# Sparse expert pair pipeline: hidden-transpose and down-projection stages each scheduled one pair later

A Trainium2 kernel in raw Bass, reviewed for correctness before it was run.

## The reference

~~~python
import numpy as np
import jax
import jax.numpy as jnp
def _softmax(x, axis=-1):
    return jax.nn.softmax(x, axis=axis)
def _gelu(x):
    return jax.nn.gelu(x, approximate=True)
def _silu(x):
    return jax.nn.silu(x)
def _sigmoid(x):
    return jax.nn.sigmoid(x)
def _layernorm(x, axis=-1, eps=1e-05):
    m = jnp.mean(x, axis=axis, keepdims=True)
    v = jnp.var(x, axis=axis, keepdims=True)
    return (x - m) / jnp.sqrt(v + eps)
def _scatter_add(tgt, idx, src, axis=0):
    return tgt.at[idx].add(src)
def _segment_sum(src, seg, n):
    return jax.ops.segment_sum(src, seg, n)
kernel_name = 'mk_seq_postln_d2_jaxref_r8_8f329f'
def setup_inputs(seed: int=0):
    np.random.seed(seed)
    _w = jnp.asarray
    def _L0_attn_setup():
        import jax, jax.numpy as jnp
        import numpy as np
        B, N, E, H = (1, 512, 256, 16)
        D = E // H
        DEGREE = 4
        LN_EPS = 1e-05
        ROPE_BASE = 10000.0
        def rope_cos_sin(n, d):
            inv_freq = 1.0 / ROPE_BASE ** (jnp.arange(0, d, 2, dtype=jnp.float32) / d)
            t = jnp.arange(n, dtype=jnp.float32)[:, None] * inv_freq[None, :]
            return (jnp.cos(t), jnp.sin(t))
        def apply_rope(x, cos, sin):
            x1, x2 = jnp.split(x, 2, axis=-1)
            c = cos[None, :, None, :]
            s = sin[None, :, None, :]
            return jnp.concatenate([x1 * c - x2 * s, x1 * s + x2 * c], axis=-1)
        def layernorm(x, scale, bias, eps=LN_EPS):
            m = jnp.mean(x, axis=-1, keepdims=True)
            v = jnp.var(x, axis=-1, keepdims=True)
            return (x - m) * jax.lax.rsqrt(v + eps) * scale + bias
        def polynomial_attention(q, k, v, degree, is_causal):
            a = jnp.einsum('bhnd,bhmd->bhnm', q, k) ** degree
            if is_causal:
                a = jnp.tril(a)
            denom = jnp.sum(a, axis=-1, keepdims=True)
            return jnp.einsum('bhnm,bhmd->bhnd', a / denom, v)
        key = jax.random.key(seed)
        k0, k1, k2 = jax.random.split(key, 3)
        x = jax.random.normal(k0, (B, N, E), dtype=jnp.float32)
        w_qkv = jax.random.normal(k1, (E, 3 * E), dtype=jnp.float32) * (1.0 / np.sqrt(E))
        w_out = jax.random.normal(k2, (E, E), dtype=jnp.float32) * (1.0 / np.sqrt(E))
        ln_scale = jnp.ones((D,), dtype=jnp.float32)
        ln_bias = jnp.zeros((D,), dtype=jnp.float32)
        return {'x': x, 'w_qkv': w_qkv, 'w_out': w_out, 'ln_scale': ln_scale, 'ln_bias': ln_bias}
    _L0_attn_in = _L0_attn_setup()
    def _L0_ffn_setup():
        import jax, jax.numpy as jnp
        import numpy as np
        B, S, D, FF, E = (4, 256, 256, 1024, 2)
        key = jax.random.key(seed)
        k0, k1, k2, k3, k4 = jax.random.split(key, 5)
        s = 0.02
        return {'hidden_states': jax.random.normal(k0, (B, S, D), jnp.float32), 'gate_w': jax.random.normal(k1, (E, D), jnp.float32) * s, 'w_gate': jax.random.normal(k2, (E, FF, D), jnp.float32) * s, 'w_up': jax.random.normal(k3, (E, FF, D), jnp.float32) * s, 'w_down': jax.random.normal(k4, (E, D, FF), jnp.float32) * s}
    _L0_ffn_in = _L0_ffn_setup()
    def _L1_attn_setup():
        import jax, jax.numpy as jnp
        import numpy as np
        import math
        FRAME_SIZE = 72
        GAMMA = 0.5
        NUM_HEADS = 32
        def rotate_half(x):
            x1, x2 = jnp.split(x, 2, axis=-1)
            return jnp.concatenate([-x2, x1], axis=-1)
        def apply_rope(x, freqs):
            return x * jnp.cos(freqs) + rotate_half(x) * jnp.sin(freqs)
        def rope_freqs(length, dim):
            theta = 10000.0 ** (-jnp.arange(0, dim, 2, dtype=jnp.float32) / dim)
            f = jnp.arange(length, dtype=jnp.float32)[:, None] * theta[None, :]
            return jnp.concatenate([f, f], axis=-1)
        key = jax.random.key(seed)
        ks = jax.random.split(key, 9)
        B, T, C = (2, 256, 256)
        s = 0.02
        return {'hidden_states': jax.random.normal(ks[0], (B, T, C), jnp.float32), 'Wq': jax.random.normal(ks[1], (C, C), jnp.float32) * s, 'bq': jnp.zeros((C,), jnp.float32), 'Wk': jax.random.normal(ks[2], (C, C), jnp.float32) * s, 'bk': jnp.zeros((C,), jnp.float32), 'Wv': jax.random.normal(ks[3], (C, C), jnp.float32) * s, 'bv': jnp.zeros((C,), jnp.float32), 'Wo': jax.random.normal(ks[4], (C, C), jnp.float32) * s, 'bo': jnp.zeros((C,), jnp.float32)}
    _L1_attn_in = _L1_attn_setup()
    def _L1_ffn_setup():
        import jax, jax.numpy as jnp
        import numpy as np
        HID = 256
        N_EXP = 32
        F_EXP = 96
        TOP_K = 6
        F_SH = 192
        B, S = (1, 128)
        key = jax.random.key(seed)
        ks = jax.random.split(key, 8)
        s = 0.02
        return {'hidden_states': jax.random.normal(ks[0], (B, S, HID), dtype=jnp.float32), 'gate_w': jax.random.normal(ks[1], (HID, N_EXP), dtype=jnp.float32) * s, 'wg': jax.random.normal(ks[2], (N_EXP, HID, F_EXP), dtype=jnp.float32) * s, 'wu': jax.random.normal(ks[3], (N_EXP, HID, F_EXP), dtype=jnp.float32) * s, 'wd': jax.random.normal(ks[4], (N_EXP, F_EXP, HID), dtype=jnp.float32) * s, 'sg': jax.random.normal(ks[5], (HID, F_SH), dtype=jnp.float32) * s, 'su': jax.random.normal(ks[6], (HID, F_SH), dtype=jnp.float32) * s, 'sd': jax.random.normal(ks[7], (F_SH, HID), dtype=jnp.float32) * s}
    _L1_ffn_in = _L1_ffn_setup()
    _d = {'L0_attn_x': _L0_attn_in['x'], 'L0_attn_w_qkv': _L0_attn_in['w_qkv'], 'L0_attn_w_out': _L0_attn_in['w_out'], 'L0_attn_ln_scale': _L0_attn_in['ln_scale'], 'L0_attn_ln_bias': _L0_attn_in['ln_bias'], 'L0_ffn_gate_w': _L0_ffn_in['gate_w'], 'L0_ffn_w_gate': _L0_ffn_in['w_gate'], 'L0_ffn_w_up': _L0_ffn_in['w_up'], 'L0_ffn_w_down': _L0_ffn_in['w_down'], 'L1_attn_Wq': _L1_attn_in['Wq'], 'L1_attn_bq': _L1_attn_in['bq'], 'L1_attn_Wk': _L1_attn_in['Wk'], 'L1_attn_bk': _L1_attn_in['bk'], 'L1_attn_Wv': _L1_attn_in['Wv'], 'L1_attn_bv': _L1_attn_in['bv'], 'L1_attn_Wo': _L1_attn_in['Wo'], 'L1_attn_bo': _L1_attn_in['bo'], 'L1_ffn_gate_w': _L1_ffn_in['gate_w'], 'L1_ffn_wg': _L1_ffn_in['wg'], 'L1_ffn_wu': _L1_ffn_in['wu'], 'L1_ffn_wd': _L1_ffn_in['wd'], 'L1_ffn_sg': _L1_ffn_in['sg'], 'L1_ffn_su': _L1_ffn_in['su'], 'L1_ffn_sd': _L1_ffn_in['sd']}
    _x0 = _d['L0_attn_x']
    _d['L0_attn_x'] = jax.random.normal(jax.random.fold_in(jax.random.key(seed), 1), (2, 1024, 256), dtype=_x0.dtype)
    del _x0
    return _d
def reference(L0_attn_x, L0_attn_w_qkv, L0_attn_w_out, L0_attn_ln_scale, L0_attn_ln_bias, L0_ffn_gate_w, L0_ffn_w_gate, L0_ffn_w_up, L0_ffn_w_down, L1_attn_Wq, L1_attn_bq, L1_attn_Wk, L1_attn_bk, L1_attn_Wv, L1_attn_bv, L1_attn_Wo, L1_attn_bo, L1_ffn_gate_w, L1_ffn_wg, L1_ffn_wu, L1_ffn_wd, L1_ffn_sg, L1_ffn_su, L1_ffn_sd):
    def _L0_attn_ref(x, w_qkv, w_out, ln_scale, ln_bias):
        import jax, jax.numpy as jnp
        import numpy as np
        B, N, E, H = (1, 512, 256, 16)
        D = E // H
        DEGREE = 4
        LN_EPS = 1e-05
        ROPE_BASE = 10000.0
        def rope_cos_sin(n, d):
            inv_freq = 1.0 / ROPE_BASE ** (jnp.arange(0, d, 2, dtype=jnp.float32) / d)
            t = jnp.arange(n, dtype=jnp.float32)[:, None] * inv_freq[None, :]
            return (jnp.cos(t), jnp.sin(t))
        def apply_rope(x, cos, sin):
            x1, x2 = jnp.split(x, 2, axis=-1)
            c = cos[None, :, None, :]
            s = sin[None, :, None, :]
            return jnp.concatenate([x1 * c - x2 * s, x1 * s + x2 * c], axis=-1)
        def layernorm(x, scale, bias, eps=LN_EPS):
            m = jnp.mean(x, axis=-1, keepdims=True)
            v = jnp.var(x, axis=-1, keepdims=True)
            return (x - m) * jax.lax.rsqrt(v + eps) * scale + bias
        def polynomial_attention(q, k, v, degree, is_causal):
            a = jnp.einsum('bhnd,bhmd->bhnm', q, k) ** degree
            if is_causal:
                a = jnp.tril(a)
            denom = jnp.sum(a, axis=-1, keepdims=True)
            return jnp.einsum('bhnm,bhmd->bhnd', a / denom, v)
        b, n, e = x.shape
        proj = x @ w_qkv
        q, k, v = jnp.split(proj, 3, axis=-1)
        q = q.reshape(b, n, H, D)
        k = k.reshape(b, n, H, D)
        v = v.reshape(b, n, H, D)
        cos, sin = rope_cos_sin(n, D)
        q = apply_rope(q, cos, sin)
        k = apply_rope(k, cos, sin)
        q = q.transpose(0, 2, 1, 3)
        k = k.transpose(0, 2, 1, 3)
        v = v.transpose(0, 2, 1, 3)
        q = layernorm(q, ln_scale, ln_bias)
        k = layernorm(k, ln_scale, ln_bias)
        out = polynomial_attention(q, k, v, DEGREE, True)
        out = out.transpose(0, 2, 1, 3).reshape(b, n, e)
        out = out @ w_out
        return out
    def _L0_ffn_ref(hidden_states, gate_w, w_gate, w_up, w_down):
        import jax, jax.numpy as jnp
        import numpy as np
        B, S, D, FF, E = (4, 256, 256, 1024, 2)
        b, s, d = hidden_states.shape
        x = hidden_states.reshape(-1, d)
        logits = x @ gate_w.T
        probs = jax.nn.softmax(logits.astype(jnp.float32), axis=-1)
        sel = jnp.argmax(probs, axis=-1)
        top_w = jnp.take_along_axis(probs, sel[:, None], axis=-1)
        onehot = jax.nn.one_hot(sel, gate_w.shape[0], dtype=x.dtype)
        g = jnp.einsum('td,efd->etf', x, w_gate)
        u = jnp.einsum('td,efd->etf', x, w_up)
        h = jax.nn.silu(g) * u
        y = jnp.einsum('etf,edf->etd', h, w_down)
        out = jnp.einsum('etd,te->td', y, onehot * top_w)
        return out.reshape(b, s, d)
    def _L1_attn_ref(hidden_states, Wq, bq, Wk, bk, Wv, bv, Wo, bo):
        import jax, jax.numpy as jnp
        import numpy as np
        import math
        FRAME_SIZE = 72
        GAMMA = 0.5
        NUM_HEADS = 32
        def rotate_half(x):
            x1, x2 = jnp.split(x, 2, axis=-1)
            return jnp.concatenate([-x2, x1], axis=-1)
        def apply_rope(x, freqs):
            return x * jnp.cos(freqs) + rotate_half(x) * jnp.sin(freqs)
        def rope_freqs(length, dim):
            theta = 10000.0 ** (-jnp.arange(0, dim, 2, dtype=jnp.float32) / dim)
            f = jnp.arange(length, dtype=jnp.float32)[:, None] * theta[None, :]
            return jnp.concatenate([f, f], axis=-1)
        B, T, C = hidden_states.shape
        H = NUM_HEADS
        dh = C // H
        def split_heads(x):
            return x.reshape(B, T, H, dh).transpose(0, 2, 1, 3)
        q = split_heads(hidden_states @ Wq.T + bq)
        k = split_heads(hidden_states @ Wk.T + bk)
        v = split_heads(hidden_states @ Wv.T + bv)
        freqs_abs = rope_freqs(T, dh)[None, None]
        q = apply_rope(q, freqs_abs)
        k = apply_rope(k, freqs_abs)
        temporal_ids = jnp.floor((jnp.arange(T) // FRAME_SIZE).astype(jnp.float32) * GAMMA).astype(jnp.int32)
        n_temp = int(math.floor((T - 1) // FRAME_SIZE * GAMMA)) + 1
        freqs_temp = rope_freqs(n_temp, dh)[temporal_ids][None, None]
        q = apply_rope(q, freqs_temp)
        k = apply_rope(k, freqs_temp)
        scores = jnp.einsum('bhqd,bhkd->bhqk', q, k) / math.sqrt(dh)
        causal = jnp.tril(jnp.ones((T, T), dtype=bool))
        scores = jnp.where(causal[None, None], scores, -jnp.inf)
        weights = jax.nn.softmax(scores, axis=-1)
        out = jnp.einsum('bhqk,bhkd->bhqd', weights, v)
        out = out.transpose(0, 2, 1, 3).reshape(B, T, H * dh)
        return out @ Wo.T + bo
    def _L1_ffn_ref(hidden_states, gate_w, wg, wu, wd, sg, su, sd):
        import jax, jax.numpy as jnp
        import numpy as np
        HID = 256
        N_EXP = 32
        F_EXP = 96
        TOP_K = 6
        F_SH = 192
        B, S = (1, 128)
        orig_shape = hidden_states.shape
        x = hidden_states.reshape(-1, HID)
        scores = jax.nn.sigmoid(x @ gate_w)
        topk_w, topk_i = jax.lax.top_k(scores, TOP_K)
        topk_w = topk_w / (jnp.sum(topk_w, axis=-1, keepdims=True) + 1e-20)
        combine = jnp.sum(jax.nn.one_hot(topk_i, N_EXP, dtype=topk_w.dtype) * topk_w[..., None], axis=1)
        g = jnp.einsum('td,edf->tef', x, wg)
        u = jnp.einsum('td,edf->tef', x, wu)
        act = jax.nn.silu(g) * u
        routed = jnp.einsum('tef,efd,te->td', act, wd, combine)
        routed = routed.reshape(orig_shape)
        shared = jax.nn.silu(hidden_states @ sg) * (hidden_states @ su) @ sd
        return routed + shared
    x = L0_attn_x
    x = _layernorm(x + _L0_attn_ref(x, L0_attn_w_qkv, L0_attn_w_out, L0_attn_ln_scale, L0_attn_ln_bias), axis=-1)
    x = _layernorm(x + _L0_ffn_ref(x, L0_ffn_gate_w, L0_ffn_w_gate, L0_ffn_w_up, L0_ffn_w_down), axis=-1)
    x = _layernorm(x + _L1_attn_ref(x, L1_attn_Wq, L1_attn_bq, L1_attn_Wk, L1_attn_bk, L1_attn_Wv, L1_attn_bv, L1_attn_Wo, L1_attn_bo), axis=-1)
    x = _layernorm(x + _L1_ffn_ref(x, L1_ffn_gate_w, L1_ffn_wg, L1_ffn_wu, L1_ffn_wd, L1_ffn_sg, L1_ffn_su, L1_ffn_sd), axis=-1)
    return x
_drawn_inputs = setup_inputs
def setup_inputs(seed=0):
    import zlib
    import numpy as np
    out = dict(_drawn_inputs(seed))
    spreads = {'L0_attn_ln_scale': (1.0, 0.2),
     'L0_attn_ln_bias': (0.0, 0.281),
     'L1_attn_bq': (0.0, 0.8),
     'L1_attn_bk': (0.0, 0.8),
     'L1_attn_bv': (0.0, 0.1),
     'L1_attn_bo': (0.0, 0.1)}
    factors = {'L0_ffn_gate_w': 3.898,
     'L0_ffn_w_gate': 2.885,
     'L0_ffn_w_up': 2.851,
     'L0_ffn_w_down': 2.853,
     'L1_attn_Wq': 8.0,
     'L1_attn_Wk': 8.0,
     'L1_attn_Wv': 4.342,
     'L1_ffn_gate_w': 8.0,
     'L1_ffn_wg': 8.0,
     'L1_ffn_wu': 8.0,
     'L1_ffn_wd': 8.0,
     'L1_ffn_sg': 3.927,
     'L1_ffn_su': 3.859,
     'L1_ffn_sd': 3.86}
    for name, (base, spread) in spreads.items():
        noise = np.random.default_rng([zlib.crc32(name.encode()), seed]).standard_normal(out[name].shape)
        drawn = base * np.exp(spread * noise) if base else spread * noise
        out[name] = jnp.asarray(drawn.astype(out[name].dtype))
    for name, factor in factors.items():
        out[name] = (out[name] * factor).astype(out[name].dtype)
    return out
~~~

## The kernel before

This version passed the check below.

Parts that the change does not touch are left out, as marked.

~~~python
from contextlib import ExitStack
from itertools import count, zip_longest
import numpy as np
import concourse.bass as bass
from concourse import mybir
F32 = mybir.dt.float32
F32R = mybir.dt.float32r
BF16 = mybir.dt.bfloat16
I32 = mybir.dt.int32
ALU = mybir.AluOpType
ACT = mybir.ActivationFunctionType
X_AXIS = mybir.AxisListType.X
XY_AXES = mybir.AxisListType.XY
P = 128
BATCH, SEQ, CH = 2, 1024, 256
TILES = SEQ // P
HALF = TILES // 2
ALL_TILES = BATCH * TILES
KB = CH // P
BANK = 512
QCH = 512
EPS = 1e-5
ROOT_STEPS = ("product", "square", "less", "first", "product 2", "square 2", "less 2", "times 2", "plus 2", "root")
FIRST_ROOT = 0x5F1FFFF9
ROOT_A, ROOT_B = 0.703952253, 2.38924456
ROOT_SCALE = (0.375 * ROOT_A) ** -2
WEIGHTS_AHEAD = 2
MANY, WIDTH, SHARED = 32, 96, 192
GATED = 2 * WIDTH
PER_EXPERT = KB * GATED + CH
ROTATING = 6
TOP_K = 6
SLOTS = SEQ + P
SORTED_TILES = SLOTS // P
GROUP = 3
ROW = CH + 2 * MANY
MANY_TILES = BATCH * SEQ * TOP_K // P + MANY
PAIRS = MANY_TILES // 2
SURE_PAIRS = -((MANY * (P - 1) - SEQ * TOP_K) // P) // 2
FIRST_PAIRS = (SEQ * TOP_K // P + MANY) // 2
FIRST_ROW = MANY_TILES * P
PE_ADDS = (8, 10, 12, 14)
IDLE_PRODUCTS = 48
SHARED_BLOCKS = (("gate", "up"), ("gate",))
HALF_ROWS = slice(P // 2, P)
KEPT_BUSY = (8, 9, 10, 11, 12, 13, 14, 15)
PARTS = ((0, 0, TILES), (1, 0, HALF), (1, HALF, HALF))
MASKED = -1e30
EXP_SHIFT = -24.0
TURNED_ON_POOL = (4, 5)
DMA = 16
# ... lines 52 to 130 left out
class SortedExperts:
    KEPT = (
# ... lines 133 to 164 left out
class SparseExperts:
    KEPT = (
# ... lines 167 to 218 left out
MAX_PLANS = {
# ... lines 220 to 229 left out
FIRST_PLANS, LATER_PLANS = (3, 0, 1), (8, 9, 4, 5, 6, 7)
WITHOUT_MAXIMA = (6, 12)
PLAN_OF_STEP = (3, 0, 1, 8, 9, None, 4, 5, 6, 7)
MAX_BANK = 4
# ... lines 234 to 236 left out
FIRST_STEPS = ((0, 0), (0, 1), (0, 2), (1, 0), (1, 4), (1, 1), (1, 5), (1, 2), (1, 6), (1, 3))
RAISED_ON_ACT = ((1, 1, 2), (1, 2, 2), (1, 3, 0))
MIXED_STEPS = ((0, 0), (1, 0), (0, 1), (0, 2), (1, 1), (1, 4), (1, 5), (1, 2), (1, 6), (1, 3))
CUT_PLACES = (((2.5, 3, 3.5, 4, 5, 7.5), (4.5, 5, 7.6, 7.7, 8, 9.9)), ((0, 1, 2, 2.0, 4, 6.5), (4, 4.5, 6.6, 6.7, 7.5, 9.5)))
# ... lines 241 to 266 left out
def build_program(nc, ins, out):
    ctx = ExitStack()
    with ctx:
        def sb(name, shape, dt=F32, stack=ctx):
            return stack.enter_context(nc.sbuf_tensor(name, shape, dt))
        def signal(name, engine, step=1):
            return Signal(ctx.enter_context(nc.semaphore(name)), engine, step)
        psum = ctx.enter_context(nc.psum_tensor("psum", [P, 8 * BANK], F32))
# ... lines 275 to 319 left out
        sorted_x, sorted_y = ([nc.dram_tensor(f"{name}_{b}", (SLOTS, CH), F32, kind="Internal").ap() for b in range(BATCH)]
                              for name in ("sorted_x", "sorted_y"))
        many_x = nc.dram_tensor("many_x", (MANY_TILES * P, ROW), F32, kind="Internal").ap()
        results = nc.dram_tensor("results", (FIRST_ROW + BATCH * SEQ * TOP_K, CH), F32, kind="Internal").ap()
# ... lines 324 to 371 left out
        def walk(work_of):
# ... lines 373 to 438 left out
            def plan_attention(A, start, late=(), during=None, tail=(), amid=None):
                tail = list(tail)
                L, poly = A.layer, not A.softmax
                HG = A.group
# ... lines 443 to 1620 left out
            def shared_down(c, j):
                if j == 0:
                    out_at[c] = s_outs.take()
                b_slot = shared_at[c, j][0]
                done = mark(downed, ml, "shared", c, j)
                s_bufs.give(b_slot, done)
                do("shared_down", c=c, j=j, b_slot=b_slot, out_free=out_at[c][1])
            def shared_add(c, start):
                s_outs.give(0, mark(added, ml, "shared", c))
                do("shared_add", c=c, ready=x_ready[c], free=start)
            def take_pair():
                middle["pair"] = pairs.take()
                return middle["pair"][0] * 1024, middle["pair"][1]
            def give_pair(done):
                pairs.give(middle["pair"][0], done)
            def scatter_some(n):
                for part in to_scatter[0:n]:
                    part()
                del to_scatter[0:n]
            def amid_last():
                route = middle["route"]
                shared_gates(0, 1)
                shared_mult(0, 1)
                route["logits"](take_pair, give_pair)
                yield
                route["by_token"](take_pair, give_pair)
                route["score"]()
                yield
                s_outs.give(0, *singles.free[2], *o_free[0])
                route["pick"]()
                yield
                route["rank"](take_pair, give_pair)
                route["slots"]()
                to_scatter.extend(route["scatter_singly"])
                scatter_some(2)
                yield
            def plan_sparse(start, unwound, norms):
                route1, route = middle["route"], plan_many_route(2, M.x_turned[1], lambda: unwound)
                for n in range(4, 8):
                    bring_experts(n, unwound)
                moments, root, scale = norms
                s_banks.free.append(pairs.free[1])
                s_banks.n, s_banks.at = 2, 1
                pairs.n, pairs.at = 1, 0
                shared_down(0, 0)
                scatter_some(2)
                shared_down(0, 1)
                scatter_some(2)
                moments()
                root()
                scale()
                route1["go_on"]()
                shared_add(0, start)
                for part in route["turn"]:
                    part(take_pair, give_pair)
                scatter_some(2)
                route["logits"](take_pair, give_pair)
                scatter_some(2)
                route["by_token"](take_pair, give_pair)
                shared_gates(1, 0)
                scatter_some(2)
                route["score"]()
                shared_mult(1, 0)
                route["pick"]()
                route["rank"](take_pair, give_pair)
                scatter_some(2)
                shared_gates(1, 1)
                scatter_some(2)
                shared_down(1, 0)
                scatter_some(2)
                route["slots"]()
                to_scatter.extend(route["scatter_singly"])
                shared_mult(1, 1)
                for p in range(4):
                    bring_pair(p, ((hidden, ml, "shared", 1, 1, "gate"),))
                shared_gates(2, 0)
                scatter_some(2)
                shared_down(1, 1)
                scatter_some(2)
                route["experts"](take_pair, give_pair)
                shared_add(1, start)
                shared_mult(2, 0)
                steps = [(c, j) for c in range(ALL_TILES // 4) for j in range(2)]
                for n in range(5, len(steps) + 1):
                    if n < len(steps):
                        shared_gates(*steps[n])
                        scatter_some(3)
                    shared_down(*steps[n - 1])
                    scatter_some(3)
                    if steps[n - 1][1]:
                        shared_add(steps[n - 1][0], start)
                    if n < len(steps):
                        shared_mult(*steps[n])
                scatter_some(len(to_scatter))
                xt_bank, xt_ring, gate_bank, hid_ring = Ring(2), Ring(3), Ring(2), Ring(2)
                ht_bank, ht_ring, y_bank, y_ring = Ring(2), Ring(2), Ring(2), Ring(10)
                chosen_ring, row_ring = Ring(6), Ring(12)
                for ring in (xt_ring, hid_ring, ht_ring, y_ring, chosen_ring, row_ring):
                    for slot in range(ring.n):
                        ring.give(slot, *start)
                for slot in range(2):
                    xt_bank.give(slot, *pairs.free[0])
                    gate_bank.give(slot, *s_banks.free[1])
                ht_bank.give(0, *s_banks.free[0])
                ht_bank.give(1, *s_outs.free[0])
                y_bank.give(0, *s_banks.free[0])
                y_bank.give(1, *s_outs.free[0])
                xt_at, hid_at, ht_at, chosen_at, row_at = {}, {}, {}, {}, {}
                last_landed = {}
                def turn_pair(p):
                    slot, arrived = pair_at[p]
                    bank, bank_free = xt_bank.take()
                    x_slot, x_free = xt_ring.take()
                    chosen_slot, chosen_free = chosen_ring.take()
                    row_slot, row_free = row_ring.take()
                    gone = mark(turned, "pair", p)
                    done = mark(act_copied, ml, "pair", p)
                    mark(routed, ml, "pair", p, "same")
                    picked = mark(routed, ml, "pair", p, "picked")
                    chosen_at[p] = (chosen_slot, mark(routed, ml, "pair", p, "chosen"))
                    row_at[p] = (row_slot, mark(routed, ml, "pair", p, "row"))
                    pair_ring.give(slot, gone, picked)
                    xt_bank.give(bank, done)
                    xt_at[p] = (x_slot, done)
                    do("turn_pair", p=p, slot=slot, arrived=arrived, bank=bank, bank_free=bank_free, x_slot=x_slot, free=x_free,
                       chosen_slot=chosen_slot, chosen_free=chosen_free, row_slot=row_slot, row_free=row_free)
                def gates(p):
                    x_slot, x_done = xt_at[p]
                    bank, bank_free = gate_bank.take()
                    h_slot, h_free = hid_ring.take()
                    gone = mark(hidden, ml, p)
                    xt_ring.give(x_slot, gone)
                    mark(silued, ml, p)
                    done = mark(multiplied, ml, p)
                    gate_bank.give(bank, done)
                    hid_at[p] = (h_slot, done)
                    do("pair_gates", p=p, x_slot=x_slot, x_done=x_done, bank=bank, bank_free=bank_free, h_slot=h_slot,
                       h_free=h_free)
                def turn_pair_hidden(p):
                    h_slot, ready = hid_at[p]
                    bank, bank_free = ht_bank.take()
                    slot, free = ht_ring.take()
                    gone = mark(turned, "pair hidden", p)
                    hid_ring.give(h_slot, gone)
                    done = mark(dve_cut, "pair hidden", p)
                    ht_bank.give(bank, done)
                    ht_at[p] = (slot, done)
                    do("turn_pair_hidden", p=p, h_slot=h_slot, ready=ready, bank=bank, bank_free=bank_free, slot=slot, free=free)
                def pair_down(p):
                    slot, ready = ht_at[p]
                    bank, bank_free = y_bank.take()
                    y_slot, y_free = y_ring.take()
                    chosen_slot, chosen_done = chosen_at[p]
                    row_slot, row_done = row_at[p]
                    gone = mark(downed, ml, p)
                    ht_ring.give(slot, gone)
                    done = mark(act_copied, ml, "y", p)
                    y_bank.give(bank, done)
                    chosen_ring.give(chosen_slot, done, row_done)
                    for n in range(2):
                        last_landed[y_slot] = landed[y_slot].event(p, n)
                    y_ring.give(y_slot, last_landed[y_slot])
                    row_ring.give(row_slot, last_landed[y_slot])
                    do("pair_down", p=p, slot=slot, ready=ready, bank=bank, bank_free=bank_free, y_slot=y_slot, y_free=y_free,
                       chosen_slot=chosen_slot, chosen_done=chosen_done, row_slot=row_slot, row_done=row_done)
                    if p == FIRST_PAIRS - 1:
                        landed_first[:] = last_landed.values()
                landed_first, back_ring, back_at = [], Ring(2), {}
                for slot in range(2):
                    back_ring.give(slot, (hidden, ml, "shared", ALL_TILES // 4 - 1, 1, "gate"))
                def bring_back(t, free):
                    slot, slot_free = back_ring.take() if t < TILES else (2 + t - TILES, ())
                    back_at[t] = (slot, back_in[slot].event(t))
                    do("bring_back", t=t, slot=slot, free=(*free, *slot_free))
                def add_back(t):
                    slot, arrived = back_at[t]
                    on_pe = t in PE_ADDS
                    if not on_pe:
                        for what in ("three", "two", "one"):
                            mark(added, ml, what, t)
                    done = mark(added, ml, "whole", t)
                    if t < TILES:
                        back_ring.give(slot, done)
                    x_ready[t // 4] = (done,)
                    do("add_back", t=t, slot=slot, arrived=arrived, on_pe=on_pe)
                def sum_back(t):
                    slot, arrived = back_at[t]
                    mark(downed, ml, "results", t)
                    do("sum_back", t=t, slot=slot, arrived=arrived, free=((act_copied, ml, "y", PAIRS - 1),))
                def store(c):
                    do("store", c=c, ready=x_ready[c])
                    stored.event(c)
                def finish(c):
                    for part in plan_norm(c):
                        part()
                    store(c)
                turn_pair(0)
                turn_pair(1)
                for p in range(PAIRS):
                    gates(p)
                    if p >= 1:
                        turn_pair_hidden(p - 1)
                    if p + 4 < PAIRS:
                        bring_pair(p + 4)
                    if p + 2 < PAIRS:
                        turn_pair(p + 2)
                    if p >= 2:
                        pair_down(p - 2)
                    t, third = divmod(p - FIRST_PAIRS - 4, 3)
                    if 0 <= t < TILES - 2:
                        if third == 0:
                            bring_back(t, landed_first)
                        elif third == 2:
                            add_back(t)
                    if (t, third) == (4, 0):
                        moments, root, scale = plan_norm(0)
                        moments()
                        root()
                    elif (t, third) == (4, 1):
                        scale()
                    elif (t, third) == (5, 0):
                        store(0)
                for t in range(TILES - 2, TILES):
                    bring_back(t, landed_first)
                turn_pair_hidden(PAIRS - 1)
                pair_down(PAIRS - 2)
                pair_down(PAIRS - 1)
                all_in = (*last_landed.values(), (downed, ml, PAIRS - 1))
                for t in range(TILES, ALL_TILES):
                    bring_back(t, all_in)
                do("idle_products")
                for t in PE_ADDS:
                    sum_back(t)
                for c in range(1, ALL_TILES // 4):
                    tiles = range(max(4 * c, TILES - 2), 4 * c + 4)
                    for t in sorted(tiles, key=lambda t: t in PE_ADDS):
                        add_back(t)
                    finish(c)
            x_ready[0] = (loading("x0"),)
            mark(dve_set, "masks")
            for c in range(1, ALL_TILES // 4):
                x_ready[c] = (loading(f"x{c}"),)
            do("begin")
            plan_weights_in(attention0)
            free, _, norms = plan_attention(attention0, (), during=during_attention)
            free, late, w_ready, tail = plan_sorted(free, norms)
            second_start[0] = free
            free, unwound, norms = plan_second_attention(attention1, free, late, w_ready, during_second, tail, amid_last)
            plan_sparse(free, unwound, norms)
        def scored_view(A, c, step, h0, p_slot, slot):
            w = key_steps(c)[step][1]
            view = pair_of_banks(slot).rearrange("p (h n) -> p h n", h=2)[:, :, 0:w]
            return view, A.probs[:, p_slot, h0:h0 + 2, 0:w]
        S, M = sorted0, sparse1
        sl, ml = S.layer, M.layer
        restart = S.zero.rearrange("p (e t) -> p e t", e=MANY)
        PIECES = [(name, half, e) for half in range(2) for name in ("gate", "up", "down") for e in range(2)]
        def piece_view(i, flat):
            return flat.rearrange("p (k n) -> p k n", k=4 if PIECES[i][0] == "down" else KB)
        def beside(c):
            return x[:, 4 * c:4 * c + 4, :] if c < 2 else M.seed[:, c - 2]
        def which_of(p, first, later):
            return (first if p < SURE_PAIRS else later)[:, 2 * p:2 * p + 2]
        def piece_part(i, part):
            name, half, e = PIECES[i]
            return S.parts[name, half][:, e, :, part, :]
        block = ctx.enter_context(nc.Block())
        walk({})
        @block.sync
        def _(sync):
            q = Queue(sync)
            def load(name, dst, src):
                sync.dma_start(dst, src).then_inc(loaded[name].by(), DMA)
            def load_x(c):
                load(f"x{c}", x[:, 4 * c:4 * c + 4, :], x_dram[:, 4 * c:4 * c + 4, :])
            def begin():
                load("ident", ident[:], ins["ident"])
                load_x(0)
                load("later", later, ins["later"])
            def attention_weights(A, free):
                L = A.layer
                for e in free:
                    q.wait_ge(*e)
                load(f"wqkv{L}", stage[:, 0:KB * 3 * CH].rearrange("p (k n) -> p k n", k=KB),
                     ins[f"wqkv{L}"].rearrange("(k p) n -> p k n", p=P))
                load(f"wo{L}", stage[:, KB * 3 * CH:KB * 4 * CH].rearrange("p (k n) -> p k n", k=KB),
                     ins[f"wo{L}"].rearrange("(k p) n -> p k n", p=P))
                if L == 0:
                    load_x(1)
            def attention_setup(A, start):
                L = A.layer
                for e in start:
                    q.wait_ge(*e)
                load(f"cos{L}", A.cos[:], ins[f"cos{L}"])
                load(f"sin{L}", A.sin[:], ins[f"sin{L}"])
                if not A.softmax:
                    load("qk_scale", A.qk_scale[:], ins["ln_scale"].partition_broadcast(P))
                    load("qk_bias", A.qk_bias[:], ins["ln_bias"].partition_broadcast(P))
            def bias_setup():
                load_x(2)
                load_x(3)
                for r in range(2):
                    load(f"bias{r}", bias[r:r + 1, :], ins["bias"].rearrange("(a n) -> a n", a=1))
                load("pick", pick[:], ins["pick"])
            def many_setup(start):
                for e in start:
                    q.wait_ge(*e)
                load(f"gw{ml}", M.gw[:], ins["router1"].rearrange("(k p) n -> p k n", p=P))
            def bring_experts(n, free):
                for e in free:
                    q.wait_ge(*e)
                sync.dma_start(M.w[:, MANY - 4 * n - 4:MANY - 4 * n, :], ins["sparse"][:, MANY - 4 * n - 4:MANY - 4 * n, :]
                               ).then_inc(experts_in[n].by(), DMA)
            def bring_pair(p, slot, free):
                q.wait_ge(scattered[0], "many", TILES * TOP_K - 1)
                if p >= SURE_PAIRS:
                    q.wait_ge(scattered[1], "many", TILES * TOP_K - 1)
                for e in free:
                    q.wait_ge(*e)
                sync.dma_start(M.xs[:, slot, :, :], many_x[2 * p * P:(2 * p + 2) * P, :].rearrange("(t p) c -> p t c", p=P)
                               ).then_inc(pair_in[slot].by(p), DMA)
            def bring_shared(free):
                for e in free:
                    q.wait_ge(*e)
                for name in ("gate", "up", "down"):
                    load(f"shared_{name}", M.shared[name][:], ins[f"shared_{name}"].rearrange("(k p) n -> p k n", p=P))
            def bring_back(t, slot, free):
                for e in free:
                    q.wait_ge(*e)
                n = P * TOP_K
                sync.dma_start(M.back[slot], results[FIRST_ROW + t * n:FIRST_ROW + (t + 1) * n, :].rearrange("(p k) c -> p k c", k=TOP_K)
                               ).then_inc(back_in[slot].by(t), DMA)
            def sorted_setup():
                load(f"gw{sl}", S.gw[:], ins["router0"].rearrange("(k p) n -> p k n", p=P))
                q.wait_ge(pool_set, "sorted", sl)
                for b in range(BATCH):
                    sync.dma_start(sorted_x[b].rearrange("(t p) c -> p t c", p=P),
                                   S.zero.unsqueeze(1).to_broadcast([P, SORTED_TILES, CH])
                                   ).then_inc(cleared.by(b), DMA)
                half = MANY_TILES // 2
                for n in range(2):
                    sync.dma_start(many_x[n * half * P:(n + 1) * half * P, :].rearrange("(t p) c -> p t c", p=P),
                                   S.blank[:].unsqueeze(1).to_broadcast([P, half, ROW])
                                   ).then_inc(cleared.by(BATCH + n), DMA)
            def bring_piece(i, slot, free):
                name, half, e = PIECES[i]
                for w in free:
                    q.wait_ge(*w)
                if name == "down":
                    f0 = (2 * e + half) * 512
                    src = ins["down0"][f0:f0 + 512, :].rearrange("(j p) n -> p j n", p=P)
                else:
                    f0 = (2 * e + half) * 512
                    src = ins[f"{name}0"][:, f0:f0 + 512].rearrange("(k p) n -> p k n", p=P)
                sync.dma_start(piece_view(i, stage[:, slot * 1024:(slot + 1) * 1024]), src
                               ).then_inc(piece_in[slot].by(i), DMA)
            def bring_sorted(b, g, slot, free):
                q.wait_ge(scattered[b], TILES - 1)
                for w in free:
                    q.wait_ge(*w)
                first = g * GROUP * P
                sync.dma_start(S.xs[slot][:], sorted_x[b][first:first + GROUP * P, :].rearrange("(t p) c -> p t c", p=P)
                               ).then_inc(sorted_in[slot].by(b, g), DMA)
            def sorted_down(b, i, out, **_):
                if out is None:
                    return
                slot, _ = out
                q.wait_ge(added, sl, "y", b, i)
                sync.dma_start(sorted_y[b][i * P:(i + 1) * P, :], S.y[:, slot, :]).then_inc(y_stored[slot].by(b, i), DMA)
            def store(c, ready):
                for e in ready:
                    q.wait_ge(*e)
                sync.dma_start(out_dram[:, 4 * c:4 * c + 4, :], x[:, 4 * c:4 * c + 4, :]).then_inc(stored.by(c), DMA)
            walk(dict(begin=begin, attention_weights=attention_weights, attention_setup=attention_setup,
                     bias_setup=bias_setup, store=store, sorted_setup=sorted_setup, many_setup=many_setup,
                     bring_experts=bring_experts, bring_pair=bring_pair, bring_shared=bring_shared, bring_back=bring_back,
                     bring_piece=bring_piece, bring_sorted=bring_sorted, sorted_down=sorted_down))
            q.wait_ge(stored, ALL_TILES // 4 - 1)
        @block.tensor
        def _(pe):
            q = Queue(pe)
            scored_max = [None, None]
            def transposes(dst, tiles):
                for i, tile in enumerate(tiles):
                    inst = pe.transpose(dst[:, i * P:(i + 1) * P], tile, ident[:])
                return inst
            def to_channels(name, tiles, ready, slot, slot_free, **_):
                q.wait_ge(*ident_in)
                for e in (*ready, *slot_free):
                    q.wait_ge(*e)
                transposes(pair_of_banks(slot), [tile[:, k:k + P] for k in range(0, tiles[0].shape[1], P) for tile in tiles]
                           ).then_inc(turned.by(*name), 1)
            def project(A, b, t, slot, slot_free, xt_done, w_ready, **_):
                cols = slice(t * P, (t + 1) * P)
                base = slot * 1024
                q.wait_ge(*xt_done)
                q.wait_ge(*w_ready)
                for e in slot_free:
                    q.wait_ge(*e)
                for k in range(KB):
                    for a, w in ((A.xt_hi, A.w_hi), (A.xt_hi, A.w_lo), (A.xt_lo, A.w_hi)):
                        opens = k == 0 and a is A.xt_hi and w is A.w_hi
                        closes = k == KB - 1 and a is A.xt_lo and not A.softmax
                        pe.matmul(psum[:, base:base + 512], a[:, k, cols], w[:, k, 0:512], start=opens, stop=closes)
                        inst = pe.matmul(psum[:, base + 512:base + 768], a[:, k, cols], w[:, k, 512:768],
                                         start=opens, stop=closes)
                if A.softmax:
                    q.wait_ge(pool_set, "bias", 5)
                    pe.matmul(psum[:, base:base + 512], ones[:], bias_rows[:, 0:512], start=False, stop=True)
                    inst = pe.matmul(psum[:, base + 512:base + 768], ones[:], bias_rows[:, 512:768],
                                     start=False, stop=True)
                inst.then_inc(projected.by(A.layer, b, t), 1)
            def turn_q(A, b, g, t0, t1, slot, q_cut, q_pair, q_pair_free, **_):
                for e in (*q_cut, *q_pair_free):
                    q.wait_ge(*e)
                transposes(pair_of_banks(q_pair), [A.q_rows[:, slot, t * P:(t + 1) * P].bitcast(F32) for t in range(t0, t1)]
                           ).then_inc(turned.by("q", A.layer, b, g, t0), 1)
            def turn_k(A, b, g, t0, t1, k_cut, k_pair, k_pair_free, **_):
                for e in (*k_cut, *k_pair_free):
                    q.wait_ge(*e)
                transposes(pair_of_banks(k_pair), [A.k_rows[:, 0, t * P:(t + 1) * P].bitcast(F32) for t in range(t0, t1)]
                           ).then_inc(turned.by("k", A.layer, b, g, t0), 1)
            def max_unit(A, maxima, **_):
                score_maxima(A, maxima, range(2))
                maxima_scored(maxima)
# ... lines 2046 to 2186 left out
            def pair_gates(p, x_slot, x_done, bank, bank_free, **_):
# ... lines 2188 to 2201 left out
                inst.then_inc(hidden.by(ml, p), 1)
            def turn_pair_hidden(p, h_slot, ready, bank, bank_free, **_):
                q.wait_ge(*ready)
                for e in bank_free:
# ... lines 2206 to 2210 left out
                inst.then_inc(turned.by("pair hidden", p), 1)
            def pair_down(p, slot, ready, bank, bank_free, **_):
                q.wait_ge(*ready)
                for e in bank_free:
# ... lines 2215 to 2315 left out
            walk(dict(to_channels=to_channels, project=project, turn_q=turn_q, turn_k=turn_k, max_unit=max_unit, turn_max=turn_max, scores=scores,
# ... lines 2317 to 2319 left out
                     many_which=many_which, idle_products=idle_products, sum_back=sum_back, turn_pair=turn_pair, pair_gates=pair_gates,
                     turn_pair_hidden=turn_pair_hidden,
                     pair_down=pair_down, shared_gates=shared_gates, shared_down=shared_down))
        @block.scalar
        def _(act):
# ... lines 2325 to 2327 left out
            def weights_cut(A, free):
                L = A.layer
# ... lines 2330 to 2340 left out
            def project(A, b, t, slot, before, u_free, on_pool=False, **_):
                base = slot * 1024
                H = A.heads
# ... lines 2344 to 2438 left out
            def pair_gates(p, bank, h_slot, h_free, **_):
# ... lines 2440 to 2443 left out
                act.activation(M.silu[:, h_slot, 0:2 * WIDTH].rearrange("p (t f) -> p t f", t=2), src[:, :, 0:WIDTH], ACT.Silu
                               ).then_inc(silued.by(ml, p), 1)
            def pair_down(p, bank, y_slot, y_free, chosen_slot, chosen_done, **_):
                q.wait_ge(downed, ml, p)
                for e in (chosen_done, *y_free):
# ... lines 2449 to 2502 left out
            walk(dict(weights_cut=weights_cut, to_channels=to_channels, project=project, head_centre=head_centre,
                     head_root=head_root, cut=cut, turn_q=turn_q, turn_k=turn_k, turn_max=turn_max, scores=scores, piece_high=piece_high,
                     sort_logits=sort_logits, sort_exp=sort_exp, turn_group=turn_group, sorted_gates=sorted_gates, turn_hidden=turn_hidden,
                     sorted_down=sorted_down, weigh=weigh, norm_root=norm_root, turn_tokens=turn_tokens,
                     many_logits=many_logits, turn_pair=turn_pair, pair_gates=pair_gates, pair_down=pair_down,
                     shared_gates=shared_gates))
        @block.vector
        def _(dve):
# ... lines 2511 to 2525 left out
            def weights_cut(A, **_):
                L = A.layer
# ... lines 2528 to 2920 left out
            def pair_gates(p, bank, h_slot, h_free, **_):
# ... lines 2922 to 2925 left out
                dve.tensor_tensor(M.hid[:, h_slot, 0:2 * WIDTH].rearrange("p (t f) -> p t f", t=2), src[:, :, WIDTH:GATED],
                                  M.silu[:, h_slot, 0:2 * WIDTH].rearrange("p (t f) -> p t f", t=2), ALU.mult
                                  ).then_inc(multiplied.by(ml, p), 1)
            def turn_pair_hidden(p, bank, slot, free, **_):
                at = (4 + 3 * bank) * BANK
                q.wait_ge(turned, "pair hidden", p)
# ... lines 2932 to 3065 left out
            walk(dict(begin=begin, attention_setup=attention_setup, weights_cut=weights_cut, to_channels=to_channels,
# ... lines 3067 to 3074 left out
                     many_which=many_which, many_go_on=many_go_on, turn_pair=turn_pair, pair_gates=pair_gates,
                     turn_pair_hidden=turn_pair_hidden, shared_mult=shared_mult, shared_add=shared_add,
                     add_back=add_back))
        @block.gpsimd
        def _(pool):
# ... lines 3080 to 3082 left out
            def attention_setup(A, start, **_):
                L = A.layer
# ... lines 3085 to 3274 left out
            def many_scatter(part, first, n, after):
# ... lines 3276 to 3281 left out
                for i in range(first, first + n):
                    t, k = i // TOP_K, i % TOP_K
                    pool.indirect_dma_start(many_x, bass.IndirectOffsetOnAxis(M.where[:, b, t, k:k + 1], 0),
                                            rows[:, b * TILES + t, :], None).then_inc(scattered[b].by("many", i), DMA)
            def pair_down(p, y_slot, row_slot, row_done, **_):
                q.wait_ge(act_copied, ml, "y", p)
                q.wait_ge(*row_done)
# ... lines 3289 to 3292 left out
            walk(dict(attention_setup=attention_setup, bias_setup=bias_setup, project=project, head_scale=head_scale, cut=cut,
                     cut_max=cut_max, norm_newton=norm_newton, norm_scale=norm_scale, mask_weights=mask_weights, sorted_setup=sorted_setup,
                     piece_low=piece_low, scatter=scatter, gather=gather, many_setup=many_setup,
                     many_scatter=many_scatter, pair_down=pair_down))
def rope_tables(base_freqs, angles, scale):
    c = np.cos(angles.astype(np.float64))
# ... lines 3299 to 3321 left out
def kernel(**inputs):
# ... lines 3323 to 3352 left out
    for name, value in arrays.items():
        value = np.ascontiguousarray(value)
        feeds[f"in_{name}"] = value
        ins[name] = nc.dram_tensor(f"in_{name}", value.shape, mybir.dt.from_np(value.dtype),
                                   kind="ExternalInput").ap()
    out = nc.dram_tensor("out", (BATCH, SEQ, CH), F32, kind="ExternalOutput").ap()
# ... lines 3359 to 3362 left out
~~~

## The change

In the main loop over the 64 expert pairs, the transpose of the gated hidden rows moves from one pair behind the gate products to two pairs behind. The down product moves from two pairs behind to three. The TensorEngine then has another pair's gate products to run while ScalarE and VectorE finish the SiLU and the multiply, so it should wait less on `multiplied`. The tail gains one more transpose and one more down product to drain the deeper pipeline.

~~~diff
--- before.py
+++ after.py
@@ -1817,16 +1817,16 @@
                 turn_pair(0)
                 turn_pair(1)
                 for p in range(PAIRS):
                     gates(p)
-                    if p >= 1:
-                        turn_pair_hidden(p - 1)
+                    if p >= 2:
+                        turn_pair_hidden(p - 2)
                     if p + 4 < PAIRS:
                         bring_pair(p + 4)
                     if p + 2 < PAIRS:
                         turn_pair(p + 2)
-                    if p >= 2:
-                        pair_down(p - 2)
+                    if p >= 3:
+                        pair_down(p - 3)
                     t, third = divmod(p - FIRST_PAIRS - 4, 3)
                     if 0 <= t < TILES - 2:
                         if third == 0:
                             bring_back(t, landed_first)
@@ -1841,8 +1841,10 @@
                     elif (t, third) == (5, 0):
                         store(0)
                 for t in range(TILES - 2, TILES):
                     bring_back(t, landed_first)
+                turn_pair_hidden(PAIRS - 2)
+                pair_down(PAIRS - 3)
                 turn_pair_hidden(PAIRS - 1)
                 pair_down(PAIRS - 2)
                 pair_down(PAIRS - 1)
                 all_in = (*last_landed.values(), (downed, ml, PAIRS - 1))
~~~

## The check

The check is the build for the chip, then a run in the instruction-level simulator with its race detector on. The run must end, and the outputs must be finite and agree with the reference within bounds. The ways it can end:

A. it passes
B. a data race: two accesses to the same memory (SBUF, PSUM or DRAM) that nothing orders, a PSUM bank conflict among them
C. a semaphore race: a wait that different increments can meet, or an increment or clear that is not ordered with a wait and can change what the wait sees
D. deadlock or hang: instructions wait on each other for ever, whether the build finds the cycle, the simulator stops, or the run times out
E. NaN or inf turns up in an output or on the way
F. wrong values: finite, but they differ from the reference by more than the check allows
G. a read of memory that was never written or still holds another tile's data, or an access out of bounds
H. the build refuses the kernel: no space, an operand or instruction that the hardware rules do not allow, or a check of the builder such as low-precision accumulation
I. the chip stops the program with an error

## The review, before the run

The plan builds dependencies by calling `take()` and `give()` on rings in plan order. A wait protects a slot only if the previous user's `give` was planned before the next `take`. Each ring whose take or give moved must therefore be recounted. The body of `Ring` is not shown. Its uses (`free[...]`, `n`, `at`) indicate a rotating index with one stored event tuple per slot.

**hid_ring, `Ring(2)`: least trusted.** `gates(p)` takes a slot. The only give after the initial fill is `hid_ring.give(h_slot, gone)` in `turn_pair_hidden`.
- Before: iteration 1 plans `gates(1)` and then `turn_pair_hidden(0)`, which gives slot 0. `gates(2)` then takes slot 0 with "pair hidden" 0 as its free event.
- After: `gates(0)` takes slot 0, `gates(1)` takes slot 1, and `gates(2)` takes slot 0 again. `turn_pair_hidden(0)` is planned only after that `gates(2)`. So `h_free` for pair 2 is still the initial `start`.
- Later trips stay one use behind. `gates(4)` receives "pair hidden" 0, while slot 0 holds pair 2, whose transpose is planned after `gates(4)`.

Three pairs are live in two slots. On PE, the products of `pair_gates(2)` are followed by the transposes that read `M.hid` slot 0 for pair 0. On VectorE, the `pair_gates(2)` multiply writes `M.hid[:, h_slot, 0:2 * WIDTH]` with `h_slot` 0. Its inputs come from `hidden` 2 and `silued` 2.

Both events precede, or are independent of, the PE transposes. PE waits for `multiplied` 0 and the `ht_bank` events, and neither orders the transposes against the multiply of pair 2. The Trainium skill's architecture overview says engines run in parallel and synchronise only through semaphores. This is therefore an unordered SBUF read and write. The transposes may well win in time because SiLU delays the multiply, but a race detector does not need the values to be wrong.

**Other rings and orders**
- `M.silu` shares `h_slot`. Its reuse is still covered if PE waits `bank_free` from `gate_bank`, which is `multiplied` p-2, before the products that ACT reads.
- `ht_ring` (2): `turn_pair_hidden(p-2)` reuses pair p-4's slot, given by `pair_down(p-4)` in iteration p-1. Safe.
- `ht_bank`, `y_bank` and `gate_bank` are given inside the function that takes them. Safe.
- `chosen_ring` (6): `turn_pair(p+2)` reuses p-4, given in iteration p-1. Safe.
- `row_ring` (12) reuses p-10. `y_ring` (10) is taken and given together. Safe.
- `xt_ring` (3): p+2 reuses p-1, already given by `gates(p-1)`. `pair_ring` does not depend on the moved stages.
- `FIRST_PAIRS` is 40. `pair_down(39)` now falls at p=42, and the first `bring_back` is at p=44, so `landed_first` is filled in time.
- Drain: the loop ends with hidden 61 and down 60. The tail does hidden 62, down 61, hidden 63, down 62 and down 63. All 64 pairs run once, and `all_in` follows them.
- Marks and `do` calls keep one shared order, so semaphore counts still match. No wait cycle appears, since the fault is a missing wait.
- Shapes, dtypes, allocations and numerics are unchanged.

A `Ring.take` that rejects a slot not yet given would fail at build instead. Nothing shown suggests such a check.

Chances: A 4%, B 85%, C 1%, D 2%, E 0.5%, F 4%, G 0.5%, H 2.5%, I 0.5%.

Forecast: B

## The result

The version failed with a data race.

~~~text
RaceCondition: Single-core race (core 0)
WRITE(sp_hid1) without proper synchronization with prior op READ(sp_hid1) which is PE instruction #6440, but this WRITE is only synchronized with PE instructions through #6439.
Prior Instruction I-10255 :  PE Matmult out=[dt.float32@psum_set+2048:[[4096, 96], [1, 128]]] in=[dt.float32@ident_set:[[128, 128], [1, 128]], dt.float32@sp_hid1_set:[[384, 128], [1, 96]]] start_tensor_calc=True stop_tensor_calc=True is_transpose=True tile_size=(128, 128) tile_position=(0, 0) 
Current Instruction I-20641 : DVE TensorTensor wait:S[silued]>=47 out=[dt.float32@sp_hid1_set:[[384, 128], [1, 192]]] in=[dt.float32@psum_set+1120:[[4096, 128], [192, 2], [1, 96]], dt.float32@sp_silu1_set:[[384, 128], [1, 192]]] op=AluOpType.mult  update:S[multiplied]++1
  Fil
~~~

## The repair

A later version passed the same check. Against the failing version:

~~~diff
--- before.py
+++ after.py
@@ -1812,44 +1812,42 @@
                     stored.event(c)
                 def finish(c):
                     for part in plan_norm(c):
                         part()
                     store(c)
                 turn_pair(0)
                 turn_pair(1)
                 for p in range(PAIRS):
                     gates(p)
-                    if p >= 2:
-                        turn_pair_hidden(p - 2)
                     if p + 4 < PAIRS:
                         bring_pair(p + 4)
                     if p + 2 < PAIRS:
                         turn_pair(p + 2)
-                    if p >= 3:
-                        pair_down(p - 3)
+                    if p >= 2:
+                        pair_down(p - 2)
+                    if p >= 1:
+                        turn_pair_hidden(p - 1)
                     t, third = divmod(p - FIRST_PAIRS - 4, 3)
                     if 0 <= t < TILES - 2:
                         if third == 0:
                             bring_back(t, landed_first)
                         elif third == 2:
                             add_back(t)
                     if (t, third) == (4, 0):
                         moments, root, scale = plan_norm(0)
                         moments()
                         root()
                     elif (t, third) == (4, 1):
                         scale()
                     elif (t, third) == (5, 0):
                         store(0)
                 for t in range(TILES - 2, TILES):
                     bring_back(t, landed_first)
-                turn_pair_hidden(PAIRS - 2)
-                pair_down(PAIRS - 3)
                 turn_pair_hidden(PAIRS - 1)
                 pair_down(PAIRS - 2)
                 pair_down(PAIRS - 1)
                 all_in = (*last_landed.values(), (downed, ml, PAIRS - 1))
                 for t in range(TILES, ALL_TILES):
                     bring_back(t, all_in)
                 do("idle_products")
                 for t in PE_ADDS:
                     sum_back(t)
~~~

## Which parts matter

Each of these was run through the same check:

- only the part of the repair at lines 1827 to 1828 (from `if p >= 3:`) of the failing version: was refused by the build ("AssertionError: ('pair hidden', 0) /   line 1768, in turn_pair_hidden: do("turn_pair_hidden", p=p, h_slot=h_slot, ready=ready, bank=bank, bank_free=bank_free, slot=slot, free=free) /   line 376, in do: work_of[unit](**what)")
- the repair without its part at lines 1821 to 1822 (from `if p >= 2:`) of the failing version: was refused by the build ("AssertionError: ('pair hidden', 0) /   line 1768, in turn_pair_hidden: do("turn_pair_hidden", p=p, h_slot=h_slot, ready=ready, bank=bank, bank_free=bank_free, slot=slot, free=free) /   line 376, in do: work_of[unit](**what)")
- the repair without its part at lines 1845 to 1846 (from `turn_pair_hidden(PAIRS - 2)`) of the failing version: was refused by the build ("AssertionError: ('pair hidden', 62) /   line 1768, in turn_pair_hidden: do("turn_pair_hidden", p=p, h_slot=h_slot, ready=ready, bank=bank, bank_free=bank_free, slot=slot, free=free) /   line 376, in do: work_of[unit](**what)")

## Why

**Fault.** `hid_ring` is declared in `hid_ring = Ring(2), Ring(3), Ring(2), Ring(2)` and has two slots. `gates(p)` takes a slot, and only `turn_pair_hidden` gives it back, through `hid_ring.give(h_slot, gone)`. The body of `Ring` is left out; by its uses, a take sees only the events given earlier in plan order.

The failing loop plans `gates(p)` and then, in the same trip, `turn_pair_hidden(p - 2)`:
- Trip 0: pair 0 takes slot 0, with free event `start`.
- Trip 1: pair 1 takes slot 1.
- Trip 2: pair 2 takes slot 0 and still sees `start`. Only afterwards is the transpose of pair 0 planned and the slot given back.
- Trip 4: pair 4 sees the event of pair 0, although pair 2 was the last to use the slot.

Every reuse of a slot therefore waits one use too early. Three pairs are live in two slots.

**The message.** Both accesses print `sp_hid1_set` with row step 384 and no offset. That is slot 0 of two 192-wide slots. The writer is the DVE multiply, and its printed wait is `S[silued]>=47`. That chain leads back through SiLU to the gate products of the same pair.

After those products, the next PE unit in plan order is the transpose of the pair two earlier, because the loop plans `turn_pair_hidden(p - 2)` straight after `gates(p)`. This fits "only synchronized with PE instructions through #6439" with the read at #6440: the products end, and the first transpose follows. The PE bodies are left out, so this assignment of numbers is inferred.

**Repair.** It restores `turn_pair_hidden(p - 1)` inside trip p. The slot of pair p-1 is given back before `gates(p + 1)` takes it, so `h_free` is the "pair hidden" event of the slot's last user. On PE, the transposes of pair p-1 also precede the products of pair p+1. This is a real ordering, so it cures the race and does not merely silence the check.

`pair_down(p - 2)` now stands before the transpose. The transpose it needs was planned one trip earlier. That new position is not needed for the cure: the version before the change had lag 1 with the transpose first, and it passed. It does keep part of the extra distance on PE between a pair's gate products and its transposes.

**Runs of parts.** All three partial versions were refused by the build, and each plans at least one pair's transpose twice:
- With the kept `turn_pair_hidden(p - 2)`, pair 0 is planned in trip 1 and again in trip 2, giving `('pair hidden', 0)`. This happens in the first two runs.
- With the kept tail `turn_pair_hidden(PAIRS - 2)`, pair 62 is planned in trip 63 and again in the drain, giving `('pair hidden', 62)`.

So the three parts belong together as one rescheduling. No partial run got as far as the race detector, so none isolates the cure by itself.

**Not settled.** The evidence does not say which pair `silued` 47 belongs to. Two alternatives were not run: lag 2 with three slots for `M.hid` (`M.silu` shares the index), and leaving `pair_down` at lag 3 with the transpose at lag 1.

## On a chip

The code leaves the DVE write and the PE read unordered, and the Trainium skill's architecture overview calls unsynchronised access to the same memory a real hazard. On a chip, PE could transpose a later pair's hidden rows and give wrong outputs, although the multiply must first wait for SiLU, so the transposes may usually win. The run stopped at the race, so nothing shown measures any damage.

## The review in hindsight

The review was right in both cause and letter. The deciding step was to replay `take` and `give` in plan order for every ring whose calls had moved. It found that "`turn_pair_hidden(0)` is planned only after that `gates(2)`", so the free event for pair 2 was still `start`. It then asked whether the remaining waits (`hidden`, `silued`, `multiplied` 0, `ht_bank`) happened to order the two accesses, and found that none did. The tool named the same two kinds of access: a PE transpose reading `sp_hid1` and a DVE multiply writing it.

It also kept the likely timing (transposes first) apart from the ordering, which separated B from F. It cleared the other rings by counts or by where their gives are planned; the run stopped at this race, so it neither contradicts nor confirms those findings.

## What to carry to other kernels

When a pipeline stage that frees a buffer is moved one trip later, recount that buffer: the number of slots must cover every pair live between the take and the give. Where waits come from a ring replayed in plan order, a take planned before the previous user's give can pick up an older event and silently lose the wait. When stages are rescheduled, change the loop and the drain together; here each partial edit planned at least one transpose twice and was refused by the build.
